# A change to a kernel

A Trainium2 kernel in raw Bass. Each change is traced through the code before it is run; then its result is given, and at the end why.

## The inputs

From the reference program:

~~~python
kernel_name = 'mk_dlrm_tower_d1_rec_r8_291c66'
~~~

The reference program's inputs, by name, type and shape:

~~~text
dense_ctx: float32 [512, 16]
ids: int32 [512, 39]
tbl_0: float32 [12500, 16]
tbl_1: float32 [12500, 16]
tbl_2: float32 [1000, 16]
tbl_3: float32 [1250, 16]
tbl_4: float32 [12500, 16]
tbl_5: float32 [125000, 16]
tbl_6: float32 [1000, 16]
tbl_7: float32 [1250, 16]
tbl_8: float32 [1250, 16]
tbl_9: float32 [1000, 16]
tbl_10: float32 [1250, 16]
tbl_11: float32 [1000, 16]
tbl_12: float32 [12500, 16]
tbl_13: float32 [12500, 16]
tbl_14: float32 [12500, 16]
tbl_15: float32 [1250, 16]
tbl_16: float32 [1000, 16]
tbl_17: float32 [12500, 16]
tbl_18: float32 [1000, 16]
tbl_19: float32 [125000, 16]
tbl_20: float32 [12500, 16]
tbl_21: float32 [1250, 16]
tbl_22: float32 [12500, 16]
tbl_23: float32 [125000, 16]
tbl_24: float32 [125000, 16]
tbl_25: float32 [1250, 16]
tbl_26: float32 [1000, 16]
tbl_27: float32 [1250, 16]
tbl_28: float32 [1000, 16]
tbl_29: float32 [1250, 16]
tbl_30: float32 [125000, 16]
tbl_31: float32 [1250, 16]
tbl_32: float32 [12500, 16]
tbl_33: float32 [125000, 16]
tbl_34: float32 [1000, 16]
tbl_35: float32 [1250, 16]
tbl_36: float32 [125000, 16]
tbl_37: float32 [12500, 16]
tbl_38: float32 [12500, 16]
W_top1: float32 [272, 512]
b_top1: float32 [512]
W_top2: float32 [512, 256]
b_top2: float32 [256]
W_top3: float32 [256, 1]
L0_rec_w0: float32 [39, 39, 128]
L0_rec_w1: float32 [39, 64, 128]
L0_rec_w2: float32 [39, 64, 128]
L0_rec_b0: float32 [128]
L0_rec_b1: float32 [128]
L0_rec_b2: float32 [128]
~~~

## The kernel

This version passes the check below.

~~~python
from contextlib import ExitStack
import numpy as np
import concourse.bass as bass
from concourse import mybir
P = 128
B = 512
F = 39
D = 16
S = 128
HALF = S // 2
DENSE = 16
H1, H2 = 512, 256
NBT = B // P
DC = 4
QPB = D // DC
N = DC * P
NCH = NBT * QPB
PARTS = 3
SR = PARTS * F
DELTAS = list(range(1, (F + 1) // 2)) + [0]
DPT = P // F
T0 = -(-len(DELTAS) // DPT)
R0 = DPT * F
R0_LAST = (len(DELTAS) - (T0 - 1) * DPT) * F
T1 = -(-F // 2)
R1_LAST = (F - (T1 - 1) * 2) * HALF
G0 = T0 // 2 + T0 % 2
G1 = T1 // 2
NSEL = 1 + T0 + T1
RING = 4
BC = 2
FIRST = G0 + G1
PER = G0 + 2 * G1
BPER = G0 + G1
assert PER % RING == 0 and BPER % BC == 0 and T1 % 2 == 0
ALU = mybir.AluOpType
ACT = mybir.ActivationFunctionType
AX = mybir.AxisListType
F32 = mybir.dt.float32
BF16 = mybir.dt.bfloat16
I32 = mybir.dt.int32
def group_no(i, kind, g):
    if kind == "L0":
        at = g
    elif kind == "L2":
        at = G0 + g
    else:
        at = G0 + G1 + g
    if isinstance(i, int) and i == 0:
        return (g if kind == "L0" else G0 + g) + 1
    if isinstance(i, int) and i == NCH:
        at = g
    return (i - 1) * PER + FIRST + at + 1
def slot(i, kind, g):
    return (group_no(i if isinstance(i, int) else 1, kind, g) - 1) % RING
def spread_no(i, kind, g):
    return i * BPER + (g if kind == "L0" else G0 + g) + 1
def tiles(kind, g):
    out = []
    last, full, end = (T0, R0, R0_LAST) if kind == "L0" else (T1, P, R1_LAST)
    for t in (2 * g, 2 * g + 1):
        if t < last:
            out.append((t, end if t == last - 1 else full))
    return out
def tower_kernel(nc, ids, tbls, sel, ident, w0a, w0b, w1, w2, biases, wt1, bt1, wt2, bt2, wt3, ctxT, out):
    with ExitStack() as ctx:
        def sb(name, shape, dt=F32):
            return ctx.enter_context(nc.sbuf_tensor(name, shape, dt))
        def psum(name, shape, dt=F32):
            return ctx.enter_context(nc.psum_tensor(name, shape, dt))
        def sem(name):
            return ctx.enter_context(nc.semaphore(name))
        ids_sb = sb("ids_sb", [P, NBT, F], I32)
        emb = sb("emb", [P, NBT, F, D])
        sel_sb = sb("sel_sb", [SR, NSEL, P], BF16)
        ident_sb = sb("ident_sb", [P, P], BF16)
        w0_sb = sb("w0_sb", [R0, T0, S])
        w0m_sb = sb("w0m_sb", [R0, T0, S])
        w1_sb = sb("w1_sb", [P, T1, S])
        w2_sb = sb("w2_sb", [P, T1, S])
        bias_sb = sb("bias_sb", [S, 3])
        part_f = sb("part_f", [P, 2, DC, F])
        parts = sb("parts", [P, DC, PARTS, F], BF16)
        xT = sb("xT", [SR, NCH, N], BF16)
        x0rep = sb("x0rep", [R0, N])
        spread = sb("spread", [P, T1, N])
        x1 = sb("x1", [P, N])
        x2 = sb("x2", [P, N])
        prod = sb("prod", [P, RING, 2, N])
        r01 = sb("r01", [P, N])
        r2 = sb("r2", [P, N])
        acc01 = sb("acc01", [P, NBT, N])
        acc2 = sb("acc2", [P, NBT, N])
        logit01 = sb("logit01", [P, B])
        logit2 = sb("logit2", [P, B])
        ctx_sb = sb("ctx_sb", [DENSE, B])
        wt1_sb = sb("wt1_sb", [P, 2, H1])
        wt1c_sb = sb("wt1c_sb", [DENSE, H1])
        bt1_sb = sb("bt1_sb", [P, H1 // P])
        wt2_sb = sb("wt2_sb", [P, H1 // P, H2])
        bt2_sb = sb("bt2_sb", [P, H2 // P])
        wt3_sb = sb("wt3_sb", [P, H2 // P])
        h1 = sb("h1", [P, H1 // P, B])
        h2 = sb("h2", [P, H2 // P, B])
        y_sb = sb("y_sb", [1, B])
        bc = psum("bc", [P, BC, 2, N])
        z0 = psum("z0", [P, N])
        z1 = psum("z1", [P, N])
        z2 = psum("z2", [P, N])
        aux = psum("aux", [P, N])
        auxT = aux[:, :].bitcast(BF16)
        ids_in = sem("ids_in")
        sel_in = sem("sel_in")
        w0_in = sem("w0_in")
        w1_in = sem("w1_in")
        w2_in = sem("w2_in")
        bias_in = sem("bias_in")
        top_in = sem("top_in")
        tile_in = [sem(f"tile_in{t}") for t in range(NBT)]
        gathered = sem("gathered")
        zeroed = sem("zeroed")
        w0_folded = sem("w0_folded")
        split = sem("split")
        transposed = sem("transposed")
        xT_ready = sem("xT_ready")
        base_done = sem("base_done")
        x0_ready = sem("x0_ready")
        spread_done = sem("spread_done")
        spread_kept = sem("spread_kept")
        prod_done = sem("prod_done")
        mm_done = sem("mm_done")
        x1_ready = sem("x1_ready")
        x2_ready = sem("x2_ready")
        r01_ready = sem("r01_ready")
        r2_ready = sem("r2_ready")
        r01_added = sem("r01_added")
        r2_added = sem("r2_added")
        logits_ready = sem("logits_ready")
        h1_done = sem("h1_done")
        h1_ready = sem("h1_ready")
        h2_done = sem("h2_done")
        h2_ready = sem("h2_ready")
        y_done = sem("y_done")
        y_ready = sem("y_ready")
        out_written = sem("out_written")
        block = ctx.enter_context(nc.Block())
        @block.sync
        def _(sp):
            sp.dma_start(ids_sb[:, :, :], ids.rearrange("(t p) f -> p t f", p=P)).then_inc(ids_in, 16)
            sp.dma_start(sel_sb[:, :, :], sel).then_inc(sel_in, 16)
            sp.dma_start(ident_sb[:, :], ident).then_inc(sel_in, 16)
            full0 = (T0 - 1) * R0
            sp.dma_start(w0_sb[:, 0:T0 - 1, :],
                         w0a[0:full0, :].rearrange("(t p) s -> p t s", p=R0)).then_inc(w0_in, 16)
            sp.dma_start(w0_sb[0:R0_LAST, T0 - 1, :], w0a[full0:, :]).then_inc(w0_in, 16)
            sp.dma_start(w0m_sb[:, 0:T0 - 1, :],
                         w0b[0:full0, :].rearrange("(t p) s -> p t s", p=R0)).then_inc(w0_in, 16)
            sp.wait_ge(zeroed, 1)
            sp.dma_start(w0m_sb[0:R0_LAST - F, T0 - 1, :], w0b[full0:, :]).then_inc(w0_in, 16)
            sp.dma_start(bias_sb[:, :], biases).then_inc(bias_in, 16)
            full1 = (T1 - 1) * P
            for w, w_sb, s in ((w1, w1_sb, w1_in), (w2, w2_sb, w2_in)):
                sp.dma_start(w_sb[:, 0:T1 - 1, :],
                             w[0:full1, :].rearrange("(t p) s -> p t s", p=P)).then_inc(s, 16)
                sp.dma_start(w_sb[0:R1_LAST, T1 - 1, :], w[full1:, :]).then_inc(s, 16)
            sp.dma_start(wt1_sb[:, :, :], wt1[0:2 * P, :].rearrange("(t p) n -> p t n", p=P)).then_inc(top_in, 16)
            sp.dma_start(wt1c_sb[:, :], wt1[2 * P:, :]).then_inc(top_in, 16)
            sp.dma_start(bt1_sb[:, :], bt1).then_inc(top_in, 16)
            sp.dma_start(wt2_sb[:, :, :], wt2.rearrange("(t p) n -> p t n", p=P)).then_inc(top_in, 16)
            sp.dma_start(bt2_sb[:, :], bt2).then_inc(top_in, 16)
            sp.dma_start(wt3_sb[:, :], wt3).then_inc(top_in, 16)
            sp.dma_start(ctx_sb[:, :], ctxT).then_inc(top_in, 16)
            sp.wait_ge(y_ready, 1)
            sp.dma_start(out.rearrange("b o -> o b"), y_sb[:, :]).then_inc(out_written, 16)
            sp.wait_ge(out_written, 16)
        @block.gpsimd
        def _(pool):
            pool.memset(w0m_sb[:, T0 - 1, :], 0.0).then_inc(zeroed, 1)
            pool.wait_ge(ids_in, 16)
            for t in range(NBT):
                for f in range(F):
                    pool.indirect_dma_start(
                        out=emb[:, t, f, :], out_offset=None, in_=tbls[f],
                        in_offset=bass.IndirectOffsetOnAxis(ap=ids_sb[:, t, f:f + 1], axis=0),
                    ).then_inc(tile_in[t], 16)
                pool.wait_ge(tile_in[t], 16 * F)
                pool.sem_inc(gathered, 1)
        @block.scalar
        def _(act):
            def take_xT(i):
                act.wait_ge(transposed, i + 1)
                act.activation(xT[:, bass.ds(i, 1), :].rearrange("p a n -> p (a n)"), auxT[0:SR, 0:N],
                               ACT.Copy).then_inc(xT_ready, 1)
            def take_base(i):
                act.wait_ge(base_done, i + 1)
                if not isinstance(i, int) or i >= 1:
                    act.wait_ge(prod_done, group_no(i - 1, "L0", G0 - 1))
                act.activation(x0rep[:, :], aux[0:R0, :], ACT.Copy).then_inc(x0_ready, 1)
            def keep_spread(i, g):
                act.wait_ge(spread_done, spread_no(i, "L1", g))
                if not isinstance(i, int) or i >= 1:
                    act.wait_ge(prod_done, group_no(i, "L2", g))
                act.activation(spread[:, 2 * g:2 * g + 2, :], bc[:, (G0 + g) % BC, :, :],
                               ACT.Copy).then_inc(spread_kept, 1)
            def relu0(i):
                act.wait_ge(mm_done, group_no(i, "L0", G0 - 1))
                if not isinstance(i, int) or i >= 1:
                    act.wait_ge(prod_done, group_no(i - 1, "L1", G1 - 1))
                    act.wait_ge(r01_added, i)
                act.activation(x1[0:HALF, :], z0[0:HALF, :], ACT.Relu,
                               bias=bias_sb[0:HALF, 0:1]).then_inc(x1_ready, 1)
                act.activation(x1[HALF:S, :], z0[0:HALF, :], ACT.Relu,
                               bias=bias_sb[0:HALF, 0:1]).then_inc(x1_ready, 1)
                act.activation(r01[HALF:S, :], z0[HALF:S, :], ACT.Relu,
                               bias=bias_sb[HALF:S, 0:1]).then_inc(r01_ready, 1)
            def relu1(i):
                act.wait_ge(mm_done, group_no(i, "L1", G1 - 1))
                act.activation(x2[0:HALF, :], z1[HALF:S, :], ACT.Relu,
                               bias=bias_sb[HALF:S, 1:2]).then_inc(x2_ready, 1)
                act.activation(x2[HALF:S, :], z1[HALF:S, :], ACT.Relu,
                               bias=bias_sb[HALF:S, 1:2]).then_inc(x2_ready, 1)
                act.activation(r01[0:HALF, :], z1[0:HALF, :], ACT.Relu,
                               bias=bias_sb[0:HALF, 1:2]).then_inc(r01_ready, 1)
            def relu2(i):
                act.wait_ge(mm_done, group_no(i + 1, "L2", G1 - 1))
                if not isinstance(i, int) or i >= 1:
                    act.wait_ge(r2_added, i)
                act.activation(r2[:, :], z2[:, :], ACT.Relu, bias=bias_sb[:, 2:3]).then_inc(r2_ready, 1)
            def one_pass(i, first=False, last=False):
                relu0(i)
                for g in range(G1):
                    keep_spread(i, g)
                    if g == 0 and not first:
                        relu2(i - 1)
                    if g == 3 and not last:
                        take_xT(i + 1)
                    if g == 4 and not last:
                        take_base(i + 1)
                relu1(i)
            take_xT(0)
            take_base(0)
            act.wait_ge(bias_in, 16)
            one_pass(0, first=True)
            with act.Fori(1, NCH - 1) as i:
                one_pass(i)
            one_pass(NCH - 1, last=True)
            relu2(NCH - 1)
            act.wait_ge(top_in, 16 * 7)
            for m in range(H1 // P):
                act.wait_ge(h1_done, m + 1)
                act.activation(h1[:, m, :], bc[:, m // 2, m % 2, :], ACT.Relu,
                               bias=bt1_sb[:, m:m + 1]).then_inc(h1_ready, 1)
            for m in range(H2 // P):
                act.wait_ge(h2_done, m + 1)
                act.activation(h2[:, m, :], (z0, z1)[m][:, :], ACT.Relu,
                               bias=bt2_sb[:, m:m + 1]).then_inc(h2_ready, 1)
            act.wait_ge(y_done, 1)
            act.activation(y_sb[:, :], z2[0:1, :], ACT.Copy).then_inc(y_ready, 1)
        @block.vector
        def _(dve):
            def split_chunk(i):
                dve.wait_ge(gathered, (i // QPB) + 1)
                if not isinstance(i, int) or i >= 1:
                    dve.wait_ge(transposed, i)
                src = emb[:, bass.ds(i // QPB, 1), :, bass.ds((i % QPB) * DC, DC)].rearrange("p a f d -> p (a d) f")
                rest, rest2 = part_f[:, 0, :, :], part_f[:, 1, :, :]
                dve.tensor_copy(parts[:, :, 0, :], src).then_inc(split, 1)
                dve.wait_ge(split, i * 4 + 1)
                dve.tensor_tensor(rest, src, parts[:, :, 0, :], ALU.subtract).then_inc(split, 1)
                dve.wait_ge(split, i * 4 + 2)
                dve.tensor_copy(parts[:, :, 1, :], rest).then_inc(split, 1)
                dve.wait_ge(split, i * 4 + 3)
                dve.tensor_tensor(parts[:, :, 2, :], rest, parts[:, :, 1, :], ALU.subtract).then_inc(split, 1)
            def free_slot(i, kind, g):
                n = group_no(i, kind, g)
                if not isinstance(n, int) or n > RING:
                    dve.wait_ge(mm_done, n - RING)
            def product0(i, g):
                dve.wait_ge(spread_done, spread_no(i, "L0", g))
                if g == 0:
                    dve.wait_ge(x0_ready, i + 1)
                free_slot(i, "L0", g)
                k, rows = len(tiles("L0", g)), tiles("L0", g)[0][1]
                dve.tensor_tensor(prod[0:rows, slot(i, "L0", g), 0:k, :], bc[0:rows, g % BC, 0:k, :],
                                  x0rep[0:rows, :].unsqueeze(1).to_broadcast([rows, k, N]),
                                  ALU.mult).then_inc(prod_done, 1)
            def product1(i, g):
                if g == 0:
                    dve.wait_ge(x1_ready, 2 * (i + 1))
                dve.wait_ge(spread_kept, i * G1 + g + 1)
                free_slot(i, "L1", g)
                dve.tensor_tensor(prod[:, slot(i, "L1", g), :, :], spread[:, 2 * g:2 * g + 2, :],
                                  x1[:, :].unsqueeze(1).to_broadcast([P, 2, N]),
                                  ALU.mult).then_inc(prod_done, 1)
            def product2(i, g):
                if g == 0:
                    dve.wait_ge(x2_ready, 2 * (i + 1))
                dve.wait_ge(spread_kept, i * G1 + g + 1)
                free_slot(i + 1, "L2", g)
                dve.tensor_tensor(prod[:, slot(i + 1, "L2", g), :, :], spread[:, 2 * g:2 * g + 2, :],
                                  x2[:, :].unsqueeze(1).to_broadcast([P, 2, N]),
                                  ALU.mult).then_inc(prod_done, 1)
            def add01(i):
                dve.wait_ge(r01_ready, 2 * (i + 1))
                a = acc01[:, bass.ds(i // QPB, 1), :].rearrange("p a n -> p (a n)")
                dve.tensor_tensor(a, a, r01[:, :], ALU.add).then_inc(r01_added, 1)
            def add2(i):
                dve.wait_ge(r2_ready, i + 1)
                a = acc2[:, bass.ds(i // QPB, 1), :].rearrange("p a n -> p (a n)")
                dve.tensor_tensor(a, a, r2[:, :], ALU.add).then_inc(r2_added, 1)
            def one_pass(i, first=False, last=False):
                for g in range(G0):
                    product0(i, g)
                if not first:
                    add01(i - 1)
                    for g in range(G1):
                        product2(i - 1, g)
                for g in range(G1):
                    product1(i, g)
                    if g == 0 and not last:
                        split_chunk(i + 1)
                    if g == 3 and not first:
                        add2(i - 1)
            dve.memset(acc01[:, :, :], 0.0)
            dve.memset(acc2[:, :, :], 0.0)
            dve.wait_ge(w0_in, 16 * 4)
            for t in range(T0):
                r = R0_LAST if t == T0 - 1 else R0
                dve.tensor_tensor(w0_sb[0:r, t, :], w0_sb[0:r, t, :], w0m_sb[0:r, t, :], ALU.add
                                  ).then_inc(w0_folded, 1)
            split_chunk(0)
            one_pass(0, first=True)
            with dve.Fori(1, NCH - 1) as i:
                one_pass(i)
            one_pass(NCH - 1, last=True)
            add01(NCH - 1)
            for g in range(G1):
                product2(NCH - 1, g)
            dve.wait_ge(r01_added, NCH)
            dve.tensor_reduce(logit01[:, :].rearrange("p (t b) -> p t b", b=P),
                              acc01[:, :, :].rearrange("p t (d b) -> p t b d", d=DC), AX.X, ALU.add
                              ).then_inc(logits_ready, 1)
            add2(NCH - 1)
            dve.wait_ge(r2_added, NCH)
            dve.tensor_reduce(logit2[:, :].rearrange("p (t b) -> p t b", b=P),
                              acc2[:, :, :].rearrange("p t (d b) -> p t b d", d=DC), AX.X, ALU.add
                              ).then_inc(logits_ready, 1)
        @block.tensor
        def _(pe):
            def turn(i):
                pe.wait_ge(split, 4 * (i + 1))
                if not isinstance(i, int) or i >= 1:
                    pe.wait_ge(x0_ready, i)
                for d in range(DC):
                    last = pe.transpose(auxT[0:SR, d * P:(d + 1) * P],
                                        parts[:, d, :, :].rearrange("p a f -> p (a f)"), ident_sb[:, :])
                last.then_inc(transposed, 1)
            def chosen(i, m, rows, dst):
                return pe.matmul(dst, sel_sb[:, m, 0:rows],
                                 xT[:, bass.ds(i, 1), :].rearrange("p a n -> p (a n)"), start=True, stop=True)
            def base(i):
                pe.wait_ge(xT_ready, i + 1)
                chosen(i, 0, R0, aux[0:R0, :]).then_inc(base_done, 1)
            def spread_rows(i, kind, g):
                n = spread_no(i, kind, g)
                b = (n - 1) % BC if isinstance(n, int) else ((g if kind == "L0" else G0 + g) % BC)
                if kind == "L0" and g < BC:
                    if not isinstance(i, int) or i >= 1:
                        pe.wait_ge(spread_kept, i * G1 - BC + g + 1)
                elif kind == "L0":
                    pe.wait_ge(prod_done, group_no(i, "L0", g - BC))
                elif g < BC:
                    pe.wait_ge(prod_done, group_no(i, "L0", G0 - BC + g))
                else:
                    pe.wait_ge(spread_kept, i * G1 + g - BC + 1)
                for j, (t, rows) in enumerate(tiles(kind, g)):
                    m = 1 + t + (T0 if kind == "L1" else 0)
                    cols = rows if kind == "L0" else P
                    last = chosen(i, m, cols, bc[0:cols, b, j, :])
                last.then_inc(spread_done, 1)
            def sum_group(i, kind, g):
                pe.wait_ge(prod_done, group_no(i, kind, g))
                z, w = {"L0": (z0, w0_sb), "L1": (z1, w1_sb), "L2": (z2, w2_sb)}[kind]
                if g == 0 and (not isinstance(i, int) or i >= 1):
                    if kind == "L0":
                        pe.wait_ge(x1_ready, 2 * i)
                        pe.wait_ge(r01_ready, 2 * i - 1)
                    elif kind == "L1":
                        pe.wait_ge(x2_ready, 2 * i)
                        pe.wait_ge(r01_ready, 2 * i)
                    elif not isinstance(i, int) or i >= 2:
                        pe.wait_ge(r2_ready, i - 1)
                count = T0 if kind == "L0" else T1
                for j, (t, rows) in enumerate(tiles(kind, g)):
                    last = pe.matmul(z[:, :], w[0:rows, t, :], prod[0:rows, slot(i, kind, g), j, :],
                                     start=(t == 0), stop=(t == count - 1))
                last.then_inc(mm_done, 1)
            def one_pass(i, first=False, last=False):
                for g in range(G0):
                    sum_group(i, "L0", g)
                    if g + BC < G0:
                        spread_rows(i, "L0", g + BC)
                    else:
                        spread_rows(i, "L1", g + BC - G0)
                if first:
                    pe.wait_ge(w1_in, 32)
                    pe.wait_ge(w2_in, 32)
                else:
                    for g in range(G1):
                        sum_group(i, "L2", g)
                for g in range(G1):
                    sum_group(i, "L1", g)
                    if g + BC < G1:
                        spread_rows(i, "L1", g + BC)
                    elif not last:
                        spread_rows(i + 1, "L0", g + BC - G1)
                    if g == 2 and not last:
                        turn(i + 1)
                    if g == 3 and not last:
                        base(i + 1)
            pe.wait_ge(sel_in, 32)
            turn(0)
            base(0)
            for g in range(BC):
                spread_rows(0, "L0", g)
            pe.wait_ge(w0_folded, T0)
            one_pass(0, first=True)
            with pe.Fori(1, NCH - 1) as i:
                one_pass(i)
            one_pass(NCH - 1, last=True)
            for g in range(G1):
                sum_group(NCH, "L2", g)
            pe.wait_ge(top_in, 16 * 7)
            pe.wait_ge(logits_ready, 2)
            for m in range(H1 // P):
                o = bc[:, m // 2, m % 2, :]
                cols = slice(m * P, (m + 1) * P)
                pe.matmul(o, wt1c_sb[:, cols], ctx_sb[:, :], start=True, stop=False)
                pe.matmul(o, wt1_sb[:, 0, cols], logit01[:, :], start=False, stop=False)
                pe.matmul(o, wt1_sb[:, 1, cols], logit2[:, :], start=False, stop=True).then_inc(h1_done, 1)
            for m in range(H2 // P):
                for k in range(H1 // P):
                    if m == 0:
                        pe.wait_ge(h1_ready, k + 1)
                    last = pe.matmul((z0, z1)[m][:, :], wt2_sb[:, k, m * P:(m + 1) * P], h1[:, k, :],
                                     start=(k == 0), stop=(k == H1 // P - 1))
                last.then_inc(h2_done, 1)
            for k in range(H2 // P):
                pe.wait_ge(h2_ready, k + 1)
                last = pe.matmul(z2[0:1, :], wt3_sb[:, k:k + 1], h2[:, k, :],
                                 start=(k == 0), stop=(k == H2 // P - 1))
            last.then_inc(y_done, 1)
def selection(bf16):
    take = np.zeros((NSEL, P), np.int64)
    take[0, :] = np.arange(P) % F
    for t in range(T0):
        for j in range(DPT):
            n = t * DPT + j
            if n < len(DELTAS):
                take[1 + t, j * F:(j + 1) * F] = (np.arange(F) + DELTAS[n]) % F
    for t in range(T1):
        take[1 + T0 + t, :] = np.minimum(2 * t + np.arange(P) // HALF, F - 1)
    rows = np.arange(SR) % F
    return (rows[:, None, None] == take[None, :, :]).astype(bf16)
def kernel(**inputs):
    import ml_dtypes
    import concourse.bacc as bacc
    from concourse.bass_utils import run_bass_kernel_spmd
    a = {k: np.asarray(v) for k, v in inputs.items()}
    bf16 = ml_dtypes.bfloat16
    fields = np.arange(F)
    h_of = np.concatenate([fields for _ in DELTAS])
    k_of = np.concatenate([(fields + d) % F for d in DELTAS])
    mirrored = (len(DELTAS) - 1) * F
    swap = np.concatenate([np.arange(HALF, S), np.arange(HALF)])
    wt1 = a["W_top1"]
    arrays = {
        "ids": a["ids"],
        "sel": selection(bf16),
        "ident": np.eye(P).astype(bf16),
        "w0a": a["L0_rec_w0"][h_of, k_of],
        "w0b": a["L0_rec_w0"][k_of, h_of][:mirrored],
        "w1": a["L0_rec_w1"].reshape(F * HALF, S)[:, swap],
        "w2": a["L0_rec_w2"].reshape(F * HALF, S),
        "biases": np.stack([a["L0_rec_b0"], a["L0_rec_b1"][swap], a["L0_rec_b2"]], axis=1),
        "wt1": np.concatenate([wt1[HALF:S], wt1[:HALF], wt1[S:]], axis=0),
        "bt1": a["b_top1"].reshape(-1, P).T,
        "wt2": a["W_top2"],
        "bt2": a["b_top2"].reshape(-1, P).T,
        "wt3": a["W_top3"].reshape(-1, P).T,
        "ctxT": a["dense_ctx"].T,
    }
    for f in range(F):
        arrays[f"tbl_{f}"] = a[f"tbl_{f}"]
    arrays = {f"{k}_dram": np.ascontiguousarray(v) for k, v in arrays.items()}
    nc = bacc.Bacc("TRN2", target_bir_lowering=False, num_devices=1)
    ap = {k: nc.dram_tensor(k, v.shape, mybir.dt.from_np(v.dtype), kind="ExternalInput").ap()
          for k, v in arrays.items()}
    out = nc.dram_tensor("out_dram", (B, 1), F32, kind="ExternalOutput").ap()
    tower_kernel(nc, ap["ids_dram"], [ap[f"tbl_{f}_dram"] for f in range(F)],
                 *[ap[f"{k}_dram"] for k in ("sel", "ident", "w0a", "w0b", "w1", "w2", "biases",
                                             "wt1", "bt1", "wt2", "bt2", "wt3", "ctxT")], out)
    r = run_bass_kernel_spmd(nc, [arrays], core_ids=[0])
    return r.results[0]["out_dram"]
~~~

## The check

Each version is built for the chip and then run in the instruction-level simulator with its race detector on. The run must end, and the outputs must be finite and agree with the reference within bounds. A version can fail by a data race, a semaphore race, a deadlock, NaN or inf, wrong values, a read of memory that it has not written, or a refusal by the build. The simulator fills memory that was never written with NaN and refuses most reads of bytes that still belong to an earlier tile. The race detector takes semaphore waits and drains, with what follows from them, as order. Queue order serves between TensorE's matmuls and transposes, except in the row-tile case below; on another engine it does not order a compute instruction's write after an earlier compute instruction's read, whatever the distance. It also counts as data races, when nothing orders them, two engines on one PSUM bank and 32-partition quadrant, reads included; two matmuls from different row tiles of one tiling mode into one bank and quadrant; and two Pool instructions in which different Q7 cores both read or both write the same 16 partitions, the cores being counted from each operand's start partition. A wait on an engine's compute instruction covers its earlier compute instructions. Most reads of SBUF or PSUM bytes last written under another tensor's name are refused, padding included.

## Change 1, to the kernel above

~~~diff
--- before.py
+++ after.py
@@ -28,31 +28,51 @@
 G1 = T1 // 2
 NSEL = 1 + T0 + T1
 RING = 4
+HRING = 2
 BC = 2
-FIRST = G0 + G1
-PER = G0 + 2 * G1
+LAG = 2
+L0S = [("L0", g) for g in range(G0)]
+L1S = [("L1", g) for g in range(G1)]
+L2S = [("L2", g) for g in range(G1)]
+FIRST, EVERY = L0S + L1S, L0S + L2S + L1S
 BPER = G0 + G1
-assert PER % RING == 0 and BPER % BC == 0 and T1 % 2 == 0
+SPLIT = {"L0": (1, 2, 3), "L2": (1, 3, 5, 7, 9), "L1": (1, 3, 5, 7)}
 ALU = mybir.AluOpType
 ACT = mybir.ActivationFunctionType
 AX = mybir.AxisListType
 F32 = mybir.dt.float32
+F32R = mybir.dt.float32r
 BF16 = mybir.dt.bfloat16
 I32 = mybir.dt.int32
-def group_no(i, kind, g):
-    if kind == "L0":
-        at = g
-    elif kind == "L2":
-        at = G0 + g
-    else:
-        at = G0 + G1 + g
+def is_split(kind, g):
+    return g in SPLIT[kind]
+def known(i, least):
+    return not isinstance(i, int) or i >= least
+def number(i, kind, g, split_only=False):
+    def count(groups):
+        return sum(1 for x in groups if is_split(*x) or not split_only)
     if isinstance(i, int) and i == 0:
-        return (g if kind == "L0" else G0 + g) + 1
-    if isinstance(i, int) and i == NCH:
-        at = g
-    return (i - 1) * PER + FIRST + at + 1
+        return count(FIRST[:FIRST.index((kind, g)) + 1])
+    order = L2S if isinstance(i, int) and i == NCH else EVERY
+    return (i - 1) * count(EVERY) + count(FIRST) + count(order[:order.index((kind, g)) + 1])
+def before(i, kind, g, back, split_only=False):
+    def some(groups):
+        return [x for x in groups if is_split(*x) or not split_only]
+    order = FIRST if isinstance(i, int) and i == 0 else L2S if isinstance(i, int) and i == NCH else EVERY
+    at = some(order).index((kind, g)) - back
+    if at >= 0:
+        return (i, *some(order)[at])
+    if not known(i, 1):
+        return None
+    assert some(FIRST)[at] == some(EVERY)[at]
+    return (i - 1, *some(EVERY)[at])
 def slot(i, kind, g):
-    return (group_no(i if isinstance(i, int) else 1, kind, g) - 1) % RING
+    return (number(i if isinstance(i, int) else 1, kind, g) - 1) % RING
+def split_slot(i, kind, g):
+    return (number(i if isinstance(i, int) else 1, kind, g, True) - 1) % HRING
+assert len(EVERY) % RING == 0 and BPER % BC == 0 and T1 % 2 == 0
+assert sum(is_split(*x) for x in EVERY) % HRING == 0
+assert not any(is_split(*x) for x in EVERY[-LAG:])
 def spread_no(i, kind, g):
     return i * BPER + (g if kind == "L0" else G0 + g) + 1
 def tiles(kind, g):
@@ -78,21 +98,23 @@
         w0m_sb = sb("w0m_sb", [R0, T0, S])
         w1_sb = sb("w1_sb", [P, T1, S])
         w2_sb = sb("w2_sb", [P, T1, S])
+        high_w = {k: sb(f"high_w_{k}", [P, len(SPLIT[k]), 2, S], F32R) for k in SPLIT}
+        low_w = {k: sb(f"low_w_{k}", [P, len(SPLIT[k]), 2, S], F32R) for k in SPLIT}
         bias_sb = sb("bias_sb", [S, 3])
         part_f = sb("part_f", [P, 2, DC, F])
         parts = sb("parts", [P, DC, PARTS, F], BF16)
-        xT = sb("xT", [SR, NCH, N], BF16)
+        xT = sb("xT", [SR, 2, N], BF16)
         x0rep = sb("x0rep", [R0, N])
         spread = sb("spread", [P, T1, N])
         x1 = sb("x1", [P, N])
         x2 = sb("x2", [P, N])
         prod = sb("prod", [P, RING, 2, N])
+        high = sb("high", [P, HRING, 2, N], F32R)
+        low = sb("low", [P, HRING, 2, N], F32R)
         r01 = sb("r01", [P, N])
         r2 = sb("r2", [P, N])
         acc01 = sb("acc01", [P, NBT, N])
         acc2 = sb("acc2", [P, NBT, N])
-        logit01 = sb("logit01", [P, B])
-        logit2 = sb("logit2", [P, B])
         ctx_sb = sb("ctx_sb", [DENSE, B])
         wt1_sb = sb("wt1_sb", [P, 2, H1])
         wt1c_sb = sb("wt1c_sb", [DENSE, H1])
@@ -100,9 +122,10 @@
         wt2_sb = sb("wt2_sb", [P, H1 // P, H2])
         bt2_sb = sb("bt2_sb", [P, H2 // P])
         wt3_sb = sb("wt3_sb", [P, H2 // P])
-        h1 = sb("h1", [P, H1 // P, B])
-        h2 = sb("h2", [P, H2 // P, B])
         y_sb = sb("y_sb", [1, B])
+        logit01, logit2 = spread[:, 0, :], spread[:, 1, :]
+        h1 = spread[:, 2:2 + H1 // P, :]
+        h2 = spread[:, 2 + H1 // P:2 + H1 // P + H2 // P, :]
         bc = psum("bc", [P, BC, 2, N])
         z0 = psum("z0", [P, N])
         z1 = psum("z1", [P, N])
@@ -120,6 +143,8 @@
         gathered = sem("gathered")
         zeroed = sem("zeroed")
         w0_folded = sem("w0_folded")
+        high_w_ready = sem("high_w_ready")
+        low_w_ready = sem("low_w_ready")
         split = sem("split")
         transposed = sem("transposed")
         xT_ready = sem("xT_ready")
@@ -128,6 +153,8 @@
         spread_done = sem("spread_done")
         spread_kept = sem("spread_kept")
         prod_done = sem("prod_done")
+        high_ready = sem("high_ready")
+        low_ready = sem("low_ready")
         mm_done = sem("mm_done")
         x1_ready = sem("x1_ready")
         x2_ready = sem("x2_ready")
@@ -187,25 +214,40 @@
                 pool.sem_inc(gathered, 1)
         @block.scalar
         def _(act):
+            def split_weights(kind, w):
+                for n, g in enumerate(SPLIT[kind]):
+                    for j, (t, rows) in enumerate(tiles(kind, g)):
+                        last = act.activation(high_w[kind][0:rows, n, j, :], w[0:rows, t, :], ACT.Copy)
+                last.then_inc(high_w_ready, 1)
             def take_xT(i):
                 act.wait_ge(transposed, i + 1)
-                act.activation(xT[:, bass.ds(i, 1), :].rearrange("p a n -> p (a n)"), auxT[0:SR, 0:N],
+                act.activation(xT[:, bass.ds(i % 2, 1), :].rearrange("p a n -> p (a n)"), auxT[0:SR, 0:N],
                                ACT.Copy).then_inc(xT_ready, 1)
             def take_base(i):
                 act.wait_ge(base_done, i + 1)
-                if not isinstance(i, int) or i >= 1:
-                    act.wait_ge(prod_done, group_no(i - 1, "L0", G0 - 1))
+                if known(i, 1):
+                    act.wait_ge(prod_done, number(i - 1, "L0", G0 - 1))
                 act.activation(x0rep[:, :], aux[0:R0, :], ACT.Copy).then_inc(x0_ready, 1)
             def keep_spread(i, g):
                 act.wait_ge(spread_done, spread_no(i, "L1", g))
-                if not isinstance(i, int) or i >= 1:
-                    act.wait_ge(prod_done, group_no(i, "L2", g))
+                if known(i, 1):
+                    act.wait_ge(prod_done, number(i, "L2", g))
                 act.activation(spread[:, 2 * g:2 * g + 2, :], bc[:, (G0 + g) % BC, :, :],
                                ACT.Copy).then_inc(spread_kept, 1)
+            def take_high(i, kind, g):
+                if not is_split(kind, g):
+                    return
+                act.wait_ge(prod_done, number(i, kind, g))
+                old = before(i, kind, g, HRING, True)
+                if old:
+                    act.wait_ge(mm_done, number(*old))
+                k, rows = len(tiles(kind, g)), tiles(kind, g)[0][1]
+                act.activation(high[0:rows, split_slot(i, kind, g), 0:k, :],
+                               prod[0:rows, slot(i, kind, g), 0:k, :], ACT.Copy).then_inc(high_ready, 1)
             def relu0(i):
-                act.wait_ge(mm_done, group_no(i, "L0", G0 - 1))
-                if not isinstance(i, int) or i >= 1:
-                    act.wait_ge(prod_done, group_no(i - 1, "L1", G1 - 1))
+                act.wait_ge(mm_done, number(i, "L0", G0 - 1))
+                if known(i, 1):
+                    act.wait_ge(prod_done, number(i - 1, "L1", G1 - 1))
                     act.wait_ge(r01_added, i)
                 act.activation(x1[0:HALF, :], z0[0:HALF, :], ACT.Relu,
                                bias=bias_sb[0:HALF, 0:1]).then_inc(x1_ready, 1)
@@ -214,7 +256,9 @@
                 act.activation(r01[HALF:S, :], z0[HALF:S, :], ACT.Relu,
                                bias=bias_sb[HALF:S, 0:1]).then_inc(r01_ready, 1)
             def relu1(i):
-                act.wait_ge(mm_done, group_no(i, "L1", G1 - 1))
+                act.wait_ge(mm_done, number(i, "L1", G1 - 1))
+                if known(i, 1):
+                    act.wait_ge(prod_done, number(i, "L2", G1 - 1))
                 act.activation(x2[0:HALF, :], z1[HALF:S, :], ACT.Relu,
                                bias=bias_sb[HALF:S, 1:2]).then_inc(x2_ready, 1)
                 act.activation(x2[HALF:S, :], z1[HALF:S, :], ACT.Relu,
@@ -222,21 +266,37 @@
                 act.activation(r01[0:HALF, :], z1[0:HALF, :], ACT.Relu,
                                bias=bias_sb[0:HALF, 1:2]).then_inc(r01_ready, 1)
             def relu2(i):
-                act.wait_ge(mm_done, group_no(i + 1, "L2", G1 - 1))
-                if not isinstance(i, int) or i >= 1:
-                    act.wait_ge(r2_added, i)
+                act.wait_ge(mm_done, number(i + 1, "L2", G1 - 1))
                 act.activation(r2[:, :], z2[:, :], ACT.Relu, bias=bias_sb[:, 2:3]).then_inc(r2_ready, 1)
             def one_pass(i, first=False, last=False):
-                relu0(i)
+                for g in range(G0):
+                    take_high(i, "L0", g)
+                    if g == 1 and not first:
+                        relu1(i - 1)
+                if first:
+                    relu0(i)
+                else:
+                    for g in range(G1):
+                        take_high(i, "L2", g)
+                        keep_spread(i, g)
+                        if g == 3:
+                            relu0(i)
                 for g in range(G1):
-                    keep_spread(i, g)
-                    if g == 0 and not first:
+                    if first:
+                        keep_spread(i, g)
+                    take_high(i, "L1", g)
+                    if g == 3 and not first:
                         relu2(i - 1)
                     if g == 3 and not last:
                         take_xT(i + 1)
-                    if g == 4 and not last:
+                    if g == 5 and not last:
                         take_base(i + 1)
-                relu1(i)
+            act.wait_ge(w0_folded, T0)
+            split_weights("L0", w0_sb)
+            act.wait_ge(w1_in, 32)
+            split_weights("L1", w1_sb)
+            act.wait_ge(w2_in, 32)
+            split_weights("L2", w2_sb)
             take_xT(0)
             take_base(0)
             act.wait_ge(bias_in, 16)
@@ -244,6 +304,9 @@
             with act.Fori(1, NCH - 1) as i:
                 one_pass(i)
             one_pass(NCH - 1, last=True)
+            relu1(NCH - 1)
+            for g in range(G1):
+                take_high(NCH, "L2", g)
             relu2(NCH - 1)
             act.wait_ge(top_in, 16 * 7)
             for m in range(H1 // P):
@@ -260,7 +323,7 @@
         def _(dve):
             def split_chunk(i):
                 dve.wait_ge(gathered, (i // QPB) + 1)
-                if not isinstance(i, int) or i >= 1:
+                if known(i, 1):
                     dve.wait_ge(transposed, i)
                 src = emb[:, bass.ds(i // QPB, 1), :, bass.ds((i % QPB) * DC, DC)].rearrange("p a f d -> p (a d) f")
                 rest, rest2 = part_f[:, 0, :, :], part_f[:, 1, :, :]
@@ -272,9 +335,22 @@
                 dve.wait_ge(split, i * 4 + 3)
                 dve.tensor_tensor(parts[:, :, 2, :], rest, parts[:, :, 1, :], ALU.subtract).then_inc(split, 1)
             def free_slot(i, kind, g):
-                n = group_no(i, kind, g)
-                if not isinstance(n, int) or n > RING:
-                    dve.wait_ge(mm_done, n - RING)
+                old = before(i, kind, g, RING)
+                if old and is_split(*old[1:]):
+                    dve.wait_ge(low_ready, number(*old, True))
+                elif old:
+                    dve.wait_ge(mm_done, number(*old))
+            def take_low(i, kind, g):
+                if not is_split(kind, g):
+                    return
+                dve.wait_ge(high_ready, number(i, kind, g, True))
+                old = before(i, kind, g, HRING, True)
+                if old:
+                    dve.wait_ge(mm_done, number(*old))
+                k, rows = len(tiles(kind, g)), tiles(kind, g)[0][1]
+                h = split_slot(i, kind, g)
+                dve.tensor_tensor(low[0:rows, h, 0:k, :], prod[0:rows, slot(i, kind, g), 0:k, :],
+                                  high[0:rows, h, 0:k, :].bitcast(F32), ALU.subtract).then_inc(low_ready, 1)
             def product0(i, g):
                 dve.wait_ge(spread_done, spread_no(i, "L0", g))
                 if g == 0:
@@ -309,18 +385,32 @@
                 a = acc2[:, bass.ds(i // QPB, 1), :].rearrange("p a n -> p (a n)")
                 dve.tensor_tensor(a, a, r2[:, :], ALU.add).then_inc(r2_added, 1)
             def one_pass(i, first=False, last=False):
-                for g in range(G0):
-                    product0(i, g)
-                if not first:
-                    add01(i - 1)
-                    for g in range(G1):
+                order = FIRST if first else EVERY
+                for n, (kind, g) in enumerate(order):
+                    if first and (kind, g) == L1S[0]:
+                        for x in L0S[-LAG:]:
+                            take_low(i, *x)
+                    if kind == "L0":
+                        product0(i, g)
+                    elif kind == "L2":
                         product2(i - 1, g)
-                for g in range(G1):
-                    product1(i, g)
-                    if g == 0 and not last:
+                    else:
+                        product1(i, g)
+                    if n >= LAG and not (first and order[n - LAG] in L0S[-LAG:]):
+                        take_low(i, *order[n - LAG])
+                    if (kind, g) == ("L2", 1):
+                        add01(i - 1)
+                    if (kind, g) == (("L1", 0) if first else ("L2", 5)) and not last:
                         split_chunk(i + 1)
-                    if g == 3 and not first:
+                    if (kind, g) == ("L1", 6) and not first:
                         add2(i - 1)
+            def split_weights(kind, w, done):
+                dve.wait_ge(high_w_ready, done)
+                for n, g in enumerate(SPLIT[kind]):
+                    for j, (t, rows) in enumerate(tiles(kind, g)):
+                        last = dve.tensor_tensor(low_w[kind][0:rows, n, j, :], w[0:rows, t, :],
+                                                 high_w[kind][0:rows, n, j, :].bitcast(F32), ALU.subtract)
+                last.then_inc(low_w_ready, 1)
             dve.memset(acc01[:, :, :], 0.0)
             dve.memset(acc2[:, :, :], 0.0)
             dve.wait_ge(w0_in, 16 * 4)
@@ -328,28 +418,35 @@
                 r = R0_LAST if t == T0 - 1 else R0
                 dve.tensor_tensor(w0_sb[0:r, t, :], w0_sb[0:r, t, :], w0m_sb[0:r, t, :], ALU.add
                                   ).then_inc(w0_folded, 1)
+            split_weights("L0", w0_sb, 1)
+            split_weights("L1", w1_sb, 2)
+            split_weights("L2", w2_sb, 3)
             split_chunk(0)
             one_pass(0, first=True)
             with dve.Fori(1, NCH - 1) as i:
                 one_pass(i)
             one_pass(NCH - 1, last=True)
-            add01(NCH - 1)
-            for g in range(G1):
-                product2(NCH - 1, g)
+            for g in range(G1 + LAG):
+                if g < G1:
+                    product2(NCH - 1, g)
+                if g >= LAG:
+                    take_low(NCH, "L2", g - LAG)
+                if g == 1:
+                    add01(NCH - 1)
             dve.wait_ge(r01_added, NCH)
-            dve.tensor_reduce(logit01[:, :].rearrange("p (t b) -> p t b", b=P),
+            dve.tensor_reduce(logit01.rearrange("p (t b) -> p t b", b=P),
                               acc01[:, :, :].rearrange("p t (d b) -> p t b d", d=DC), AX.X, ALU.add
                               ).then_inc(logits_ready, 1)
             add2(NCH - 1)
             dve.wait_ge(r2_added, NCH)
-            dve.tensor_reduce(logit2[:, :].rearrange("p (t b) -> p t b", b=P),
+            dve.tensor_reduce(logit2.rearrange("p (t b) -> p t b", b=P),
                               acc2[:, :, :].rearrange("p t (d b) -> p t b d", d=DC), AX.X, ALU.add
                               ).then_inc(logits_ready, 1)
         @block.tensor
         def _(pe):
             def turn(i):
                 pe.wait_ge(split, 4 * (i + 1))
-                if not isinstance(i, int) or i >= 1:
+                if known(i, 1):
                     pe.wait_ge(x0_ready, i)
                 for d in range(DC):
                     last = pe.transpose(auxT[0:SR, d * P:(d + 1) * P],
@@ -357,7 +454,7 @@
                 last.then_inc(transposed, 1)
             def chosen(i, m, rows, dst):
                 return pe.matmul(dst, sel_sb[:, m, 0:rows],
-                                 xT[:, bass.ds(i, 1), :].rearrange("p a n -> p (a n)"), start=True, stop=True)
+                                 xT[:, bass.ds(i % 2, 1), :].rearrange("p a n -> p (a n)"), start=True, stop=True)
             def base(i):
                 pe.wait_ge(xT_ready, i + 1)
                 chosen(i, 0, R0, aux[0:R0, :]).then_inc(base_done, 1)
@@ -365,12 +462,12 @@
                 n = spread_no(i, kind, g)
                 b = (n - 1) % BC if isinstance(n, int) else ((g if kind == "L0" else G0 + g) % BC)
                 if kind == "L0" and g < BC:
-                    if not isinstance(i, int) or i >= 1:
+                    if known(i, 1):
                         pe.wait_ge(spread_kept, i * G1 - BC + g + 1)
                 elif kind == "L0":
-                    pe.wait_ge(prod_done, group_no(i, "L0", g - BC))
+                    pe.wait_ge(prod_done, number(i, "L0", g - BC))
                 elif g < BC:
-                    pe.wait_ge(prod_done, group_no(i, "L0", G0 - BC + g))
+                    pe.wait_ge(prod_done, number(i, "L0", G0 - BC + g))
                 else:
                     pe.wait_ge(spread_kept, i * G1 + g - BC + 1)
                 for j, (t, rows) in enumerate(tiles(kind, g)):
@@ -379,21 +476,30 @@
                     last = chosen(i, m, cols, bc[0:cols, b, j, :])
                 last.then_inc(spread_done, 1)
             def sum_group(i, kind, g):
-                pe.wait_ge(prod_done, group_no(i, kind, g))
                 z, w = {"L0": (z0, w0_sb), "L1": (z1, w1_sb), "L2": (z2, w2_sb)}[kind]
-                if g == 0 and (not isinstance(i, int) or i >= 1):
+                if g == 0 and known(i, 1):
                     if kind == "L0":
-                        pe.wait_ge(x1_ready, 2 * i)
                         pe.wait_ge(r01_ready, 2 * i - 1)
                     elif kind == "L1":
-                        pe.wait_ge(x2_ready, 2 * i)
                         pe.wait_ge(r01_ready, 2 * i)
-                    elif not isinstance(i, int) or i >= 2:
-                        pe.wait_ge(r2_ready, i - 1)
                 count = T0 if kind == "L0" else T1
-                for j, (t, rows) in enumerate(tiles(kind, g)):
-                    last = pe.matmul(z[:, :], w[0:rows, t, :], prod[0:rows, slot(i, kind, g), j, :],
-                                     start=(t == 0), stop=(t == count - 1))
+                rows_of = tiles(kind, g)
+                if not is_split(kind, g):
+                    pe.wait_ge(prod_done, number(i, kind, g))
+                    for j, (t, rows) in enumerate(rows_of):
+                        last = pe.matmul(z[:, :], w[0:rows, t, :], prod[0:rows, slot(i, kind, g), j, :],
+                                         start=(t == 0), stop=(t == count - 1))
+                else:
+                    n, h = SPLIT[kind].index(g), split_slot(i, kind, g)
+                    pe.wait_ge(high_ready, number(i, kind, g, True))
+                    for j, (t, rows) in enumerate(rows_of):
+                        for v in (high_w, low_w):
+                            pe.matmul(z[:, :], v[kind][0:rows, n, j, :], high[0:rows, h, j, :],
+                                      start=(t == 0 and v is high_w), stop=False)
+                    pe.wait_ge(low_ready, number(i, kind, g, True))
+                    for j, (t, rows) in enumerate(rows_of):
+                        last = pe.matmul(z[:, :], high_w[kind][0:rows, n, j, :], low[0:rows, h, j, :],
+                                         start=False, stop=(t == count - 1))
                 last.then_inc(mm_done, 1)
             def one_pass(i, first=False, last=False):
                 for g in range(G0):
@@ -402,28 +508,30 @@
                         spread_rows(i, "L0", g + BC)
                     else:
                         spread_rows(i, "L1", g + BC - G0)
-                if first:
-                    pe.wait_ge(w1_in, 32)
-                    pe.wait_ge(w2_in, 32)
-                else:
+                if not first:
                     for g in range(G1):
                         sum_group(i, "L2", g)
+                        if g + BC < G1:
+                            spread_rows(i, "L1", g + BC)
                 for g in range(G1):
                     sum_group(i, "L1", g)
-                    if g + BC < G1:
+                    if first and g + BC < G1:
                         spread_rows(i, "L1", g + BC)
-                    elif not last:
+                    if last:
+                        continue
+                    if g == 1:
+                        turn(i + 1)
+                    if g == 3:
+                        base(i + 1)
+                    if g >= G1 - BC:
                         spread_rows(i + 1, "L0", g + BC - G1)
-                    if g == 2 and not last:
-                        turn(i + 1)
-                    if g == 3 and not last:
-                        base(i + 1)
             pe.wait_ge(sel_in, 32)
             turn(0)
             base(0)
             for g in range(BC):
                 spread_rows(0, "L0", g)
             pe.wait_ge(w0_folded, T0)
+            pe.wait_ge(low_w_ready, 3)
             one_pass(0, first=True)
             with pe.Fori(1, NCH - 1) as i:
                 one_pass(i)
~~~

### Trace

1. Hunks in order.
 - Constants: `HRING = 2`, `LAG = 2`, `SPLIT`; `group_no` becomes `number`; `before` and `split_slot` are new.
 - SBUF: adds `high_w`, `low_w`, `high`, `low` in F32R; `xT` shrinks to two slots; `logit01`, `logit2`, `h1`, `h2` become views of `spread`.
 - Semaphores: `high_w_ready`, `low_w_ready`, `high_ready`, `low_ready`.
 - Scalar: `split_weights`, `take_high`, a new pass order, `relu1` moved into the next pass, and a `r2_added` wait removed.
 - Vector: `free_slot` rewritten; `take_low`, a new pass order, `split_weights`.
 - Tensor: `sum_group` gets a three-product path with waits on `high_ready` and `low_ready`; three z waits removed; spreads of L1 moved into the L2 loop; `turn` and `base` moved.

2. Numbers. `DELTAS` is 1..19 plus 0, so 20 entries; DPT = 128 // 39 = 3; T0 = 7; R0 = 117; R0_LAST = 78; T1 = 20; R1_LAST = 64. G0 = 3 + 1 = 4, G1 = 10, NCH = 16, BPER = 14. FIRST has 14 groups and EVERY 24. Split groups: 7 in FIRST, 12 in EVERY. 24 % 4, 14 % 2, 20 % 2 and 12 % 2 are all 0. EVERY's last two are L1 8 and 9, neither split. All the asserts hold.

3. Does the count agree across the pass boundary? In the loop form at pass 0, L1 g gives -24 + 14 + (15 + g) = 5 + g; the integer form gives 4 + g + 1, the same. The split count gives -12 + 7 + 8 + k = 3 + k, again equal. At NCH, L2 1 is split number 15*12 + 7 + 1 = 188, slot 1, and `before(..., 2, True)` gives L1 5 of pass 15, number 14*12 + 7 + 11 = 186, slot 1. Rings line up.

4. Is there space? Per partition the old tensors total about 178,980 bytes. Added: the weight halves 2 * 12 * 2 * 512 = 24,576 and `high` plus `low` 16,384. Removed: 14,336 from `xT` and 16,384 from the four aliased tensors. The new total is near 189,220 bytes, under the roughly 208 KiB the Trainium skill's SBUF page calls usable.

5. Operands: `high[...]` is F32R written by a ScalarE Copy from SBUF; `low` is a VectorE subtract of two SBUF inputs, both starting at partition 0, so the start quadrants agree. Matmuls pair F32R with F32R. Rows: L0 3 has one tile of 78 rows, and `take_high` uses k = 1, rows = 78, matching what `product0` wrote. For L2 9, `prod` is written on 128 rows and the weights of tile 19 on 64, and the matmul reads 64. No unwritten byte is read.

6. Weight split at the start. ScalarE waits `w0_folded` 7, then `w1_in` and `w2_in`, and raises `high_w_ready` to 3. VectorE folds first, then waits 1, 2, 3 and raises `low_w_ready` to 3. TensorE waits `low_w_ready` 3 after its first `turn`, `base` and two spreads. `base` needs `xT_ready`, from `take_xT(0)` after the scalar split. `turn(0)` needs `split` 4, from `split_chunk(0)`, which follows the vector split. Neither split needs TensorE, so the start moves on.

7. First pass on TensorE, by hand. Before `one_pass` it issues `spread_rows(0, "L0", 0)` and 1, so `spread_done` reaches 2.
 - g = 0: `sum_group(0, "L0", 0)` is not split; it waits `prod_done` 1. Then `spread_rows(i, "L0", 2)` waits `prod_done` 1 and raises `spread_done` to 3.
 - g = 1: `sum_group(0, "L0", 1)` is split. It waits `high_ready` 1, issues the four products with `high`, then meets `pe.wait_ge(low_ready, number(i, kind, g, True))`, that is `low_ready >= 1`. Only after that call does the code reach `spread_rows(i, "L0", 3)`, which would raise `spread_done` to 4.

8. The same pass on VectorE: who raises `low_ready` to 1?
 - n = 0: `product0(0, 0)` waits `spread_done` 1 and `x0_ready` 1.
 - n = 1: `product0(0, 1)` waits `spread_done` 2.
 - n = 2: `product0(0, 2)` waits `spread_done` 3, met by g = 0 on TensorE. Then `take_low(0, "L0", 0)` returns at once, since group 0 is not split.
 - n = 3: `product0(0, 3)` comes first and waits `spread_done, spread_no(0, "L0", 3)` = 4. Only behind it in the loop body stands `take_low(i, *order[n - LAG])`, which for n = 3 is L0 1 and is the first increment of `low_ready`.

9. Could an earlier line break this? `low_ready` is incremented in `take_low` alone; `split_weights` raises `low_w_ready`. The special case `for x in L0S[-LAG:]` takes L0 2 and 3, and only at L1 0, later still. `spread_done` is incremented in `spread_rows` alone, on TensorE, whose queue is held at the `low_ready` wait. ScalarE does `take_high(0, "L0", 1)` and then `take_high(0, "L0", 2)`, whose `before` is None, so it needs only `prod_done` 3; at L0 3 it stops on `prod_done` 4. It raises neither semaphore. So TensorE waits for `low_ready` 1, VectorE waits for `spread_done` 4, and each is behind the other in its own queue. The cycle is closed in pass 0.

10. Remaining places, briefly.
 - `xT` slots: `take_xT(i + 1)` overwrites chunk i - 1 after `transposed`, and `turn(i + 1)` follows all of chunk i - 1's spreads on TensorE, so it is ordered.
 - Removed `r2_added` in `relu2`: the awaited `mm_done` follows products that VectorE issued after the previous `add2`; closed.
 - `logit01` in `spread[:, 0, :]`: `product2(NCH - 1, 0)` reads it before `add01`, and `r01_added` NCH covers that read.
 - `high` reuse waits `mm_done` of the old group, and that matmul waited `low_ready`, so the VectorE read of `high` is done.

11. Weighing. No space or operand fault shows, and the buffer reuses examined are ordered. The wait cycle needs no unlucky schedule: pass 0 reaches it every time, before any output exists. With G0 = 4, BC = 2 and LAG = 2, the lag on VectorE asks for a spread that TensorE issues only after the lagged group has been summed. The forecast is a hang, with `low_ready` at 0 and `spread_done` at 3.

Verdict before the run: it deadlocks (chance of passing: 3 in 100).

### Result

The version deadlocked.

~~~text
DeadlockException: Deadlock detected!
simulate(): machine quiescent with 43 timeline(s) still parked — deadlock:
  core 0 I-1549: parked on SemWait { wait: SyncWait { sync_type: semaphore, id: 125, ant_name: Some("low_ready"), wait_mode: sem_ge_imm, wait_value: Some(1), wait_reg: None }, receive_overhead_ns: 29 }
  core 0 I-1573: parked on Devic
~~~

## Trying a fix

Steps 7 to 9 found this fault: the message's `low_ready` wait for 1, I-1549, is TensorE's for L0 1. `LAG = 2` equals `BC`, setting the same trap at L1 in pass 0 and at later L0 groups; a shorter lag mends all.

~~~diff
--- before.py
+++ after.py
@@ -31,5 +31,5 @@
 HRING = 2
 BC = 2
-LAG = 2
+LAG = 1
 L0S = [("L0", g) for g in range(G0)]
 L1S = [("L1", g) for g in range(G1)]
~~~

Spread n follows sum n - 2, whose low half now comes right after product n - 1. The pass 0 special case takes only L0 3 early, L0 2 having gone behind product 3; the drain loop ends at L2 9, and the `EVERY[-LAG:]` assert holds. Counts and space are unchanged. Low halves keep their order, and every ring reuse keeps its wait. The remaining risk is a race or an F32R accuracy fault that the hang hid. Chance of passing: 86 in 100.

The patched version passed the check.

The run confirms that a lag of 1 ends the hang and that no race or accuracy fault was hidden behind it; the patched version was not run on a chip. The patch cures the fault. It gives up one group of lag on VectorE, in the drain loop too, where no spread is awaited. Another place is TensorE's `one_pass`, with `spread_rows` issued ahead of the `low_ready` wait; no run tested that.

## Why change 1 failed

The rule is queue order: the Trainium skill's PSUM page says that VectorE's queue is strictly first in, first out and that matmuls run in program order, so a wait holds back every increment behind it. Before the change `sum_group` waited there only on `prod_done`, which the products raise directly.

A chip would hang too (not run): the waits cannot be met, and the skill's page on debugging hangs lists unsatisfiable semaphore waits.

The trace in hindsight. The verdict was right. Steps 7 to 9 decided it, and the message shows the wait they named.

Recounts agree: 14 and 24 groups, 7 and 12 of them split; split numbers 188 and 186, both slot 1; 178,980 + 24,576 + 16,384 - 14,336 - 16,384 = 189,220 bytes.

The failed run stopped in pass 0, so it says nothing about step 10's reuses. The patched version keeps those lines and passed, which supports their closure under the checker. No step rested on a left-out line.

To carry over. When a change adds a second producer stage that one queue runs some groups late and another queue waits for, walk both queues through the groups of each form of the pass. Check that no wait ahead of the late increment needs, directly or through a third queue, something the waiting queue issues only afterwards.
